# A change to a kernel

A Trainium2 kernel in raw Bass. Each change is traced through the code before it is run; then its result is given, and at the end why.

## The inputs

The reference program's inputs, by name, type and shape:

~~~text
L0_attn_hidden_states: float32 [8, 256, 256]
L0_attn_Wq: float32 [2048, 256]
L0_attn_Wk: float32 [2048, 256]
L0_attn_Wv: float32 [4096, 256]
L0_attn_Wo: float32 [256, 4096]
L0_attn_Wq_conv: float32 [2048, 128, 4]
L0_attn_bq_conv: float32 [2048]
L0_attn_Wk_conv: float32 [2048, 128, 4]
L0_attn_bk_conv: float32 [2048]
L0_attn_Wg: float32 [16, 256]
L0_attn_bg: float32 [16]
L0_attn_Wb: float32 [16, 256]
L0_attn_bb: float32 [16]
L0_ffn_gate_w: float32 [256, 7]
L0_ffn_expert_bias: float32 [7]
L0_ffn_shared_w1: float32 [1, 256, 256]
L0_ffn_shared_w2: float32 [1, 128, 256]
L0_ffn_routed_w1: float32 [7, 256, 256]
L0_ffn_routed_w2: float32 [7, 128, 256]
L1_attn_w_qkv: float32 [768, 256]
L1_attn_w_swiglu: float32 [2048, 256]
L1_attn_w_out: float32 [256, 1024]
L1_ffn_gate_w: float32 [8, 256]
L1_ffn_w1: float32 [8, 176, 256]
L1_ffn_w2: float32 [8, 176, 256]
L1_ffn_w3: float32 [8, 256, 176]
L1_ffn_sw1: float32 [352, 256]
L1_ffn_sw2: float32 [352, 256]
L1_ffn_sw3: float32 [256, 352]
L2_attn_wq: float32 [256, 256]
L2_attn_bq: float32 [256]
L2_attn_wk: float32 [256, 256]
L2_attn_bk: float32 [256]
L2_attn_wv: float32 [256, 256]
L2_attn_bv: float32 [256]
L2_attn_wo: float32 [256, 256]
L2_attn_bo: float32 [256]
L2_ffn_Wsh_up: float32 [2, 256, 128]
L2_ffn_Wsh_down: float32 [2, 128, 256]
L2_ffn_Wrt_up: float32 [16, 256, 128]
L2_ffn_Wrt_down: float32 [16, 128, 256]
L2_ffn_W_router: float32 [256, 16]
L3_attn_Wq: float32 [16, 256]
L3_attn_Wk: float32 [16, 256]
L3_attn_Wog: float32 [256, 256]
L3_attn_Wig: float32 [256, 256]
L3_attn_g_weight: float32 [256]
L3_ffn_W_router: float32 [8, 256]
L3_ffn_W_sgate: float32 [1, 256]
L3_ffn_Ws_gate_up: float32 [256, 1408]
L3_ffn_Ws_down: float32 [704, 256]
L3_ffn_We_gate_up: float32 [8, 256, 352]
L3_ffn_We_down: float32 [8, 176, 256]
~~~

## The kernel

This version passes the check below. Parts that the changes do not touch are left out, as marked.

~~~python
import concourse.bass as bass
from concourse import mybir
from contextlib import ExitStack
F32 = mybir.dt.float32
F32R = mybir.dt.float32r
BF16 = mybir.dt.bfloat16
I32 = mybir.dt.int32
F16 = mybir.dt.float16
ACT = mybir.ActivationFunctionType
ALU = mybir.AluOpType
AX = mybir.AxisListType
P = 128
B, S, D = 8, 256, 256
T = B * S
NT = T // P
KC = D // P
W = 512
NW = T // W
LN_EPS = 1e-5
L0_E, L0_F = 7, 128
L0_CAP = max(1, T // L0_E)
SHIFTS = (26, 22, 18, 14, 10, 6, 2, 0)
# ... lines 23 to 34 left out
PIECE = HEAD_COLS // PIECES
# ... lines 36 to 40 left out
NH, HD = 32, 8
# ... lines 42 to 45 left out
GK, GC = 16, 32
# ... lines 47 to 52 left out
        self.J, self.act, self.scale = J, act, scale
# ... lines 54 to 60 left out
        self.hid = F // self.HC
# ... lines 62 to 68 left out
        self.steps = NW * J
# ... lines 70 to 85 left out
        (self.pieces, self.steps, self.ln, self.tr, self.l0, self.moe, self.rt, self.added, self.blocks, self.xd, self.gates) = before
# ... lines 87 to 96 left out
EXPERTS = NW * L0_E
EARLY_UPS = 2 * len(SHIFTS) + NW
# ... lines 99 to 108 left out
def build(nc, d, out):
    with ExitStack() as ctx:
# ... lines 111 to 115 left out
        class Region:
            def __init__(self, lo, hi):
                self.hi, self.at = hi, lo
            def put(self, name, shape, dt=F32):
                t = nc.alloc_sbuf_tensor_at(name, shape, dt, offset=self.at)
                self.at += size_of(shape, dt)
                assert self.at <= self.hi, (name, self.at - self.hi)
                return t
        main = Region(-(-nc.sbuf_base // 64) * 64, nc.sbuf_usable_end)
        X = main.put('X', [P, NT, D])
        XTH = main.put('XTH', [P, KC, T], F32R)
        xtl = main.at
        XTL = main.put('XTL', [P, KC, T], F32R)
        RAW = main.put('RAW', [P, RAW_SLOTS, RAW_COLS])
        IDZ = main.put('IDZ', [P, S])
        TAB = main.put('TAB', [P, 2, P])
        ID, BLK, ONE = TAB[:, 0, :], TAB[0:112, 1, 0:112], TAB[0:112, 1, 112:113]
        ONE16 = main.put('ONE16', [P, 16])
        CSH = main.put('CSH', [112, len(SHIFTS)], I32)
        RWS = main.put('RWS', [P, 4, KC, 64], F32R)
        HALVES = main.put('HALVES', [32, 16])
        SEVEN = main.put('SEVEN', [P, 2 * NT], I32)
# ... lines 138 to 144 stand in the diff
        SD = main.put('SD', [P, 2 * NT])
        NB = main.put('NB', [P, NT])
        RS = main.put('RS', [P, 2 * NT])
        TRB = main.put('TRB', [P, 2, P], BF16)
        IOH = main.put('IOH', [P, P], F16)
        IDH = main.put('IDH', [P, NT], F16)
        M128 = main.put('M128', [P, NT])
        RST = main.put('RST', [P, 16, NT])
        W12 = main.put('W12', [P, 2, NT])
        SGT = main.put('SGT', [P, NT])
        POSI = main.put('POSI', [P, 2 * NT], I32)
        IDX = main.put('IDX', [P, NBP], I32)
        EBI = main.put('EBI', [1, NBP], I32)
        xn0 = main.at
        XN = main.put('XN', [P, NT, D])
        a0, a1 = main.at, nc.sbuf_usable_end
        r = Region(a0, a1)
        WH = r.put('WH', [P, FFNW], F32R)
        WL = r.put('WL', [P, FFNW], F32R)
        HID = r.put('HID', [P, L0_E, T])
        sc0 = r.at
        SC = r.put('SC', [112, T])
        sg0 = r.at
        SG = r.put('SG', [112, T], BF16)
# ... lines 169 to 171 left out
        SCW = Region(sg0, r.at).put('SCW', [P, NT, 112])
        CB = r.put('CB', [P, NT, 16])
        SM = r.put('SM', [P, 3, NT])
        LO, CAND, INC = (r.put(n, [112, 1], I32) for n in ('LO', 'CAND', 'INC'))
        CNT, FLG, NF = (r.put(n, [112, 1]) for n in ('CNT', 'FLG', 'NF'))
        LEAST = r.put('LEAST', [P, 8])
        LEFT = r.put('LEFT', [P, 8])
# ... lines 179 to 194 stand in the diff
        MCR = r.put('MCR', [P, 3 * P + 2 * NT + 16 * NT + 16])
        r = Region(xn0, a0)
        SGS = r.put('SGS', [P, 2, W])
        SHH = r.put('SHH', [P, 2, W], F32R)
# ... lines 199 to 201 left out
        MXG = Region(xn3, a0).put('MXG', [P, XGS, D])
        r = Region(a0, a1)
# ... lines 204 to 206 left out
        PRD = Region(r.at, a1).put('PRD', [P, 2, NT, 16])
# ... lines 208 to 213 left out
        r2 = Region(m0, a1)
# ... lines 215 to 329 left out
        r = Region(xtl, xtl + size_of([P, KC, T], F32R))
        GS2, SL, OB, GJ = (r.put(n, [P, 2, 2, D]) for n in ('GS2', 'SL', 'OB', 'GJ'))
        bank = [ctx.enter_context(nc.psum_tensor(f'bank{i}', [P, W], F32)) for i in range(8)]
        dgates = nc.dram_tensor('dgates', [2 * HK + 1, T], F32).ap()
        dxn = nc.dram_tensor('dxn', [T, D], F32).ap()
        dyo = nc.dram_tensor('dyo', [NBP * P, D], F32).ap()
        def sem(name):
            return ctx.enter_context(nc.semaphore(name))
# ... lines 338 to 341 left out
        w_ready = sem('w_ready')
        x_done = sem('x_done')
        dve_step = sem('dve_step')
# ... lines 345 to 352 stand in the diff
        xn_out, shared_added, half_added = sem('xn_out'), sem('shared_added'), sem('half_added')
        x_in = [sem(f'x_in{i}') for i in range(XGS)]
        y_out = [sem(f'y_out{i}') for i in range(3)]
# ... lines 356 to 359 left out
        up_done, act_done, prod_done, h_done = sem('up_done'), sem('act_done'), sem('prod_done'), sem('h_done')
        hh_done, h_ready, down_done = sem('hh_done'), sem('h_ready'), sem('down_done')
# ... lines 362 to 433 left out
        step = Steps()
        def f32(ap):
            return ap.bitcast(F32)
# ... lines 437 to 452 left out
        def front_moments(dve, st, g):
            tiles, part = tiles_of(g)
            if st.tailed:
                dve.wait_ge(x_done, st.xd - NT + GROUP * (g + 1))
# ... lines 457 to 462 left out
            nc.vector.tensor_scalar(VE[:, part], MV[:, part, 1], LN_EPS, None, ALU.add).then_inc(ln_var, 1)
# ... lines 464 to 466 left out
        def front_deviations(dve, st, g):
            part = tiles_of(g)[1]
            dve.wait_ge(ln_sd, GROUPS * st.ln + g + 1)
            step(nc.vector.reciprocal(RS[:, part], SD[:, part]))
            nc.vector.scalar_tensor_tensor(NB[:, part], MV[:, part, 0], -1.0, RS[:, part], ALU.mult, ALU.mult).then_inc(ln_rs, 1)
        def front_norm(act, st, g):
# ... lines 473 to 477 left out
            for t in tiles_of(g)[0]:
                nc.scalar.activation(rows_of(st, t), X[:, t, :], ACT.Identity, bias=NB[:, t:t + 1],
                                     scale=RS[:, t:t + 1]).then_inc(xn_ready, 1)
# ... lines 481 to 540 left out
        def pair_high(act, o, n, p):
            act.wait_ge(turned, n * HALF + p + 1)
            nc.scalar.activation(XTH[:, :, p * 2 * P:(p + 1) * 2 * P], o[:, :].rearrange('p (k t) -> p k t', k=KC),
                                 ACT.Copy).then_inc(xt_hi, 1)
        def pair_low(dve, o, n, p):
            dve.wait_ge(xt_hi, n * HALF + p + 1)
            part = slice(p * 2 * P, (p + 1) * 2 * P)
            nc.vector.tensor_tensor(XTL[:, :, part], o[:, :].rearrange('p (k t) -> p k t', k=KC), f32(XTH[:, :, part]),
                                    ALU.subtract).then_inc(xt_lo, 1)
# ... lines 550 to 561 left out
        def best_two(lo, hi, E):
            n = hi - lo
            le, rk, cb = LE[:, lo:hi, 0:E], RK[:, lo:hi, 0:E], CB[:, lo:hi, 0:E]
            most = SM[:, 2, lo:hi]
            wide = most.unsqueeze(2).to_broadcast([P, n, E])
            order = ORD[:, 0:E].unsqueeze(1).to_broadcast([P, n, E])
            for src, dst in ((le, rk), (cb, cb)):
                step(nc.vector.tensor_reduce(most, src, AX.X, ALU.max))
                step(nc.vector.tensor_tensor(dst, src, wide, ALU.is_ge))
                step(nc.vector.tensor_tensor(dst, dst, order, ALU.mult))
                step(nc.vector.tensor_reduce(most, dst, AX.X, ALU.max))
                step(nc.vector.tensor_tensor(dst, dst, wide, ALU.is_equal))
                if dst is rk:
                    step(nc.vector.scalar_tensor_tensor(cb, rk, -4.0, le, ALU.mult, ALU.add))
            step(nc.vector.tensor_tensor(rk, rk, cb, ALU.add))
# ... lines 577 to 583 stand in the diff
            last.then_inc(l0_turned, 1)
        def count0_tensor(pe, st, n):
            pe.wait_ge(flags, len(SHIFTS) * st.l0 + n + 1)
            nc.tensor.matmul(bank[4][0:112, 0:1], BLK, FLG[:, :], start=True, stop=True).then_inc(nflags, 1)
        def least0_tensor(pe, st):
            pe.wait_ge(l0_made, 6 * st.l0 + 4)
            nc.tensor.transpose(bank[5][:, 0:112], f32(LOW[:, :]), ID[0:112, 0:112]).then_inc(l0_turned, 1)
        def ranks0_tensor(pe, st):
            n = L0_E * NT
            pe.wait_ge(l0_made, 6 * st.l0 + 5)
# ... lines 594 to 620 stand in the diff
        def route0_vector(dve, st):
            dve.wait_ge(r_logits, HALF * (st.rt + 1))
            nc.vector.tensor_tensor(LG[:, :, 0:8], bank[4][:, 0:NT * 16].rearrange('p (t e) -> p t e', e=16)[:, :, 0:8],
                                    EB[:, :].unsqueeze(1).to_broadcast([P, NT, 8]), ALU.add).then_inc(l0_made, 1)
            dve.wait_ge(l0_sigmoid, st.l0 + 1)
            best_two(0, NT, L0_E)
            le, rk, cb = (t[:, :, 0:L0_E] for t in (LE, RK, CB))
            step(nc.vector.tensor_tensor(cb, le, rk, ALU.mult))
            step(nc.vector.tensor_scalar(rk, rk, 1.0, None, ALU.subtract))
            step(nc.vector.tensor_tensor(cb, cb, rk, ALU.add))
            for half in range(2):
                tiles = slice(8 * half, 8 * half + 8)
                nc.vector.tensor_copy(SCW[:, tiles, :].rearrange('p t (e r) -> p t e r', r=16),
# ... lines 634 to 640 stand in the diff
                                         accum_out=CNT[:, :]))
            nc.vector.tensor_scalar(FLG[:, :], CNT[:, :], float(L0_CAP), None, ALU.is_ge).then_inc(flags, 1)
        def search0_least(dve, st, n):
            dve.wait_ge(nflags, len(SHIFTS) * st.l0 + n + 1)
            step(nc.vector.tensor_scalar(NF[:, :], bank[4][0:112, 0:1], 1.0, 1.0, ALU.max, ALU.subtract))
            step(nc.vector.tensor_scalar(INC[:, :], NF[:, :], float(1 << SHIFTS[n]), None, ALU.mult))
# ... lines 647 to 667 stand in the diff
            step(nc.vector.tensor_tensor(flat(KEPT), flat(KEPT), total(1), ALU.subtract))
            step(nc.vector.tensor_tensor(flat(KEPT), flat(KEPT), total(2), ALU.add))
            product(EARLY_UPS + 1)
# ... lines 671 to 680 stand in the diff
            ff = st.f
            pe.wait_ge(w_ready, st.pieces + j + 1)
            for m in range(2):
                for k in range(KC):
# ... lines 685 to 687 left out
        def down_tensor(st, j, a, first, final, low=6):
            col = j * st.f.cols + st.f.cols - D
            for u in range(W // P):
                hid = slice(u * P, (u + 1) * P)
                last = mm3(bank[low + u // 2][:, (u % 2) * D:(u % 2 + 1) * D],
                           (HH[:, a, hid], HL[:, LOW_SLOT[a], hid]), (WH[:, col:col + D], WL[:, col:col + D]),
                           first and u % 2 == 0, final and u % 2 == 1)
            last.then_inc(down_done, 1)
        def round_tensor(pe, st, i):
            ff = st.f
            before = at(nc.tensor, i, ff.J, st.steps)
            for j in range(ff.J):
                up_tensor(pe, st, j, j % 2, at(nc.tensor, i, W, 0)).then_inc(up_done, 1)
                if j:
                    pe.wait_ge(h_ready, before + j)
# ... lines 703 to 705 left out
        def last_down(pe, st, count):
            pe.wait_ge(h_ready, count)
            down_tensor(st, st.f.J - 1, (st.f.J - 1) % 2, False, True)
        def round_scalar(act, st, i):
            ff = st.f
            before = at(nc.scalar, i, ff.J, st.steps)
            for j in range(ff.J):
                act.wait_ge(up_done, before + (j + 1))
                nc.scalar.activation(GS[:, j % 2, :], bank[j % 2][:, :], ff.act).then_inc(act_done, 1)
                if j >= 2:
                    act.wait_ge(down_done, before + (j - 1))
                act.wait_ge(h_done, before + (j + 1))
                nc.scalar.activation(HH[:, j % 2, :], HF[:, j % 2, :], ACT.Copy).then_inc(hh_done, 1)
        def round_vector(dve, st, i):
            ff = st.f
            before = at(nc.vector, i, ff.J, st.steps)
            for j in range(ff.J):
                a = j % 2
                dve.wait_ge(act_done, before + (j + 1))
                nc.vector.tensor_tensor(HF[:, a, :], GS[:, a, :], bank[2 + a][:, :], ALU.mult).then_inc(h_done, 1)
                if j == 0 and not isinstance(i, int):
                    dve.wait_ge(down_done, before)
                    add_result(st, nc.vector.snap(i * (W // P) - W // P)).then_inc(x_done, 1)
                if j >= 2:
                    dve.wait_ge(down_done, before + (j - 1))
                dve.wait_ge(hh_done, before + (j + 1))
                nc.vector.tensor_tensor(HL[:, LOW_SLOT[a], :], HF[:, a, :], f32(HH[:, a, :]), ALU.subtract).then_inc(h_ready, 1)
        def add_result(st, tile, low=6):
            for q in range(2):
                x = X[:, bass.ds(tile + 2 * q, 2), :]
                last = nc.vector.scalar_tensor_tensor(x, bank[low + q][:, :].rearrange('p (t d) -> p t d', t=2),
                                                      st.f.scale, x, ALU.mult, ALU.add)
            return last
        def rounds(eng, one_round, st):
            one_round(eng, st, 0)
            with eng.Fori(1, NW) as i:
                one_round(eng, st, i)
        def aft_tensor(pe, st):
            pe.wait_ge(xt_lo, st.tr * HALF)
            rounds(pe, round_tensor, st)
            last_down(pe, st, st.steps + NW * st.f.J)
        def aft_vector(dve, st):
            rounds(dve, round_vector, st)
# ... lines 749 to 755 stand in the diff
            front_tensor(pe, st)
            def up(s):
                w, j = (s, 0) if s < NW else expert_of(s - NW)
                if s >= 2:
                    pe.wait_ge(h_done, st.steps + s - 1)
                up_tensor(pe, st, j, s % 2, w * W).then_inc(up_done, 1)
            def shared_out(w):
                pe.wait_ge(h_ready, st.steps + w + 1)
# ... lines 764 to 787 stand in the diff
            up(2)
            scores0_tensor(pe, st, 1)
            up(3)
            for n in range(SEARCH):
                if n < NW:
                    shared_out(n)
                up(NW + 2 * n)
                up(NW + 2 * n + 1)
                count0_tensor(pe, st, n)
            up(EARLY_UPS)
            least0_tensor(pe, st)
# ... lines 799 to 815 stand in the diff
            route0_scalar(act, st)
            def silu(s):
                act.wait_ge(up_done, st.steps + s + 1)
                nc.scalar.activation(GS[:, s % 2, :], bank[s % 2][:, :], ACT.Silu).then_inc(act_done, 1)
            def shared_high(w):
                if w >= 2:
                    act.wait_ge(down_done, st.steps + w - 1)
                act.wait_ge(h_done, st.steps + w + 1)
                nc.scalar.activation(HH[:, w % 2, :], HF[:, w % 2, :], ACT.Copy).then_inc(hh_done, 1)
# ... lines 825 to 831 stand in the diff
            scores0_kept(act, st, 0, 0)
            shared_high(0)
            silu(2)
            scores0_kept(act, st, 1, 0)
            shared_high(1)
            silu(3)
            for n in range(SEARCH):
                if n < 2:
# ... lines 840 to 858 stand in the diff
            def product(s):
                w, j = (s, 0) if s < NW else expert_of(s - NW)
                o = HID[:, j - 1, w * W:(w + 1) * W] if j else HF[:, s % 2, :]
                dve.wait_ge(act_done, st.steps + s + 1)
                nc.vector.tensor_tensor(o, GS[:, s % 2, :], bank[2 + s % 2][:, :], ALU.mult).then_inc(h_done, 1)
            def shared_low(w):
                if w >= 2:
                    dve.wait_ge(down_done, st.steps + w - 1)
                dve.wait_ge(hh_done, st.steps + w + 1)
                nc.vector.tensor_tensor(HL[:, LOW_SLOT[w % 2], :], HF[:, w % 2, :], f32(HH[:, w % 2, :]), ALU.subtract).then_inc(h_ready, 1)
# ... lines 869 to 888 stand in the diff
            shared_low(0)
            scores0_kept(dve, st, 1, 1)
            shared_low(1)
            for n in range(SEARCH):
                if n:
                    product(NW - 1 + 2 * n)
                search0_flags(dve, st, n)
                if n == 0:
                    product(2)
                    product(3)
                product(NW + 2 * n)
# ... lines 900 to 903 left out
                search0_least(dve, st, n)
            product(EARLY_UPS - 1)
            keep0_flags(dve, st)
# ... lines 907 to 932 stand in the diff
        def slots_of(st, e_major, E):
            return bank[COUNT][:, e_major * 256:e_major * 256 + E * NT].rearrange('p (e t) -> p e t', t=NT)
        def moe_logits(pe, st, p):
# ... lines 936 to 949 left out
        def logits_high(act, st, p):
# ... lines 951 to 953 left out
            nc.scalar.activation(LGS[:, p % 2, :], bank[p % 2][0:32, 0:2 * P], ACT.Copy).then_inc(lg_sb, 1)
# ... lines 955 to 965 left out
        def shared_down(pe, st, s):
# ... lines 967 to 969 left out
            pe.wait_ge(h_ready, st.steps + s + 1)
            if j == 0 and st.added + w:
                pe.wait_ge(shared_added, st.added + w)
            for u in range(W // P):
                hid = slice(u * P, (u + 1) * P)
# ... lines 975 to 977 left out
            last.then_inc(down_done, 1)
# ... lines 979 to 991 left out
        def moe_tensor(pe, st):
# ... lines 993 to 1019 left out
            def up(b, col):
                n = st.blocks + b
                pe.wait_ge(b_xlo, n + 1)
                if b >= 2:
                    pe.wait_ge(b_hid, n - 1)
                for k in range(KC):
                    part = bass.ds(col + k * (m.piece if m.gated else P), F2)
                    x = slice(k * P, (k + 1) * P)
                    last = mm3(bank[UP_BANK[b % 2]][:, 0:F2], (GH[:, b % DEEP, x], GL[:, b % DEEP, x]), (MWH[:, part], MWL[:, part]),
                               k == 0, k == KC - 1)
                last.then_inc(b_up, 1)
# ... lines 1031 to 1039 left out
            def down(b, col):
# ... lines 1041 to 1044 left out
                for c in range(m.HC):
                    part = bass.ds(col + c * m.piece + (F2 if m.gated else KC * P), D)
# ... lines 1047 to 1087 left out
        def shared_scalar(act, st, s):
            a = s % 2
            act.wait_ge(up_done, st.steps + s + 1)
            nc.scalar.activation(SGS[:, a, :], bank[a][:, :], st.m.act).then_inc(act_done, 1)
            if st.m.gated:
                act.wait_ge(h_done, st.gates + s + 1)
            else:
                act.wait_ge(act_done, st.steps + s + 1)
            nc.scalar.activation(SHH[:, a, :], SGS[:, a, :], ACT.Copy).then_inc(hh_done, 1)
# ... lines 1097 to 1100 left out
        def pieces_high(act, st, lo, hi):
            for j in range(lo, hi):
# ... lines 1103 to 1105 left out
                nc.scalar.activation(MWH[:, at_:at_ + cols], RAW[:, n % RAW_SLOTS, 0:cols], ACT.Copy).then_inc(w_hi, 1)
        def moe_scalar(act, st):
# ... lines 1108 to 1113 left out
            if m.E + 1 == 9 and st.name == 'L3':
                nc.scalar.activation(SGT[:, :].unsqueeze(2), bank[LOGIT][:, 0:256].rearrange('p (t e) -> p t e', e=16)[:, :, 8:9], ACT.Sigmoid).then_inc(sg_done, 1)
                act.wait_ge(sg_done, st.moe - 3)
# ... lines 1117 to 1123 left out
            def high(b):
                act.wait_ge(b_turned, st.blocks + b + 1)
                nc.scalar.activation(GH[:, b % DEEP, :], bank[X_BANK[b % 2]][:, 0:D], ACT.Copy).then_inc(b_xhi, 1)
# ... lines 1127 to 1133 left out
            def hidden_high(b):
                n = st.blocks + b
                act.wait_ge(b_hturned, n + 1)
                nc.scalar.activation(HTH[0:m.hid, b % DEEP, 0:m.HC, :],
                                     bank[TURNED_BANK[b % 2]][0:m.hid, 0:m.HC * P].rearrange('p (c t) -> p c t', t=P),
                                     ACT.Copy).then_inc(b_hhi, 1)
# ... lines 1140 to 1146 left out
            if not m.gated:
                nc.scalar.sem_inc(b_act, m.blocks)
# ... lines 1149 to 1178 left out
        def moe_shift(dve, st):
# ... lines 1180 to 1183 left out
            nc.vector.tensor_tensor(ML1[:, :, 0:E], lg, MS[:, 0, :].unsqueeze(2).to_broadcast([P, NT, E]), ALU.subtract).then_inc(routed, 1)
# ... lines 1185 to 1222 left out
        def moe_hot(dve, st, c):
# ... lines 1224 to 1232 left out
            nc.vector.tensor_tensor(BHOT[:, c % 2, :, :], LOH[:, cols].unsqueeze(2).to_broadcast([P, CHUNK, P]),
                                    IOH[:, :].unsqueeze(1).to_broadcast([P, CHUNK, P]), ALU.is_equal).then_inc(r_hot, 1)
# ... lines 1235 to 1246 left out
        def shared_vector(dve, st, s):
            a = s % 2
            dve.wait_ge(act_done, st.steps + s + 1)
            if st.m.gated:
                nc.vector.tensor_tensor(SGS[:, a, :], SGS[:, a, :], bank[2 + a][:, :], ALU.mult).then_inc(h_done, 1)
            dve.wait_ge(hh_done, st.steps + s + 1)
            nc.vector.tensor_tensor(SHL[:, a, :], SGS[:, a, :], f32(SHH[:, a, :]), ALU.subtract).then_inc(h_ready, 1)
        def shared_add(dve, st, w):
            dve.wait_ge(down_done, st.steps + st.m.J * (w + 1))
# ... lines 1256 to 1266 left out
        def combine(dve, st, t):
            n = NT * st.moe + t
            x = X[:, t, :]
            if t % (W // P) == 0:
                dve.wait_ge(shared_added, st.added + t // (W // P) + 1)
# ... lines 1272 to 1278 left out
            last.then_inc(x_done, 1)
        def moe_vector(dve, st):
# ... lines 1281 to 1305 left out
            def low(b):
                n = st.blocks + b
                dve.wait_ge(b_xhi, n + 1)
                nc.vector.tensor_tensor(GL[:, b % DEEP, :], bank[X_BANK[b % 2]][:, 0:D], f32(GH[:, b % DEEP, :]),
                                        ALU.subtract).then_inc(b_xlo, 1)
            def product(b):
                dve.wait_ge(b_act, st.blocks + b + 1)
                nc.vector.tensor_tensor(HB[:, b % DEEP, 0:m.F], HB[:, b % DEEP, 0:m.F], bank[UP_BANK[b % 2]][:, m.F:2 * m.F], ALU.mult).then_inc(b_hid, 1)
            def hidden_low(b):
                dve.wait_ge(b_hhi, st.blocks + b + 1)
                nc.vector.tensor_tensor(HTL[0:m.hid, b % DEEP, 0:m.HC, :],
                                        bank[TURNED_BANK[b % 2]][0:m.hid, 0:m.HC * P].rearrange('p (c t) -> p c t', t=P),
                                        f32(HTH[0:m.hid, b % DEEP, 0:m.HC, :]), ALU.subtract).then_inc(b_hlo, 1)
# ... lines 1319 to 1353 left out
        def moe_pool(pool, st):
            m = st.m
            for j in range(m.pieces):
# ... lines 1357 to 1362 left out
                nc.gpsimd.tensor_tensor(MWL[:, at_:at_ + cols], RAW[:, n % RAW_SLOTS, 0:cols], f32(MWH[:, at_:at_ + cols]),
                                        ALU.subtract).then_inc(w_ready, 1)
# ... lines 1365 to 1375 left out
            for t in range(NT):
                if t >= YGS // 2:
                    pool.wait_ge(x_done, st.xd + t - YGS // 2 + 1)
# ... lines 1379 to 1590 left out
        def attn0_pool(pool, st):
            def piece_lo(parity, slot, split):
                part = slice(slot * PIECE, (slot + 1) * PIECE)
# ... lines 1594 to 1665 left out
        def attn1_scalar(act, st):
# ... lines 1667 to 1684 left out
            for t in range(NT):
                if t >= 4:
                    act.wait_ge(aft_pool, NT + 2 * (t - 4) + 2)
                nc.scalar.activation(WF[:, t % 4, D:2 * D], QKS[:, t, D:2 * D], ACT.Exp,
                                     scale=RS[:, 2 * t + 1:2 * t + 2]).then_inc(aft_act, 1)
# ... lines 1690 to 1745 left out
        def attn2_tensor(pe, st):
# ... lines 1747 to 1794 left out
            def batch(b, prev=True, new=True, following=True):
# ... lines 1796 to 1833 left out
                def output(t):
# ... lines 1835 to 1838 left out
                    for _ in range(1):
                        for c in range(KC):
                            part = slice(t * P, (t + 1) * P)
# ... lines 1842 to 1886 left out
        def attn2_scalar(act, st):
            def high(b, c):
# ... lines 1889 to 1896 left out
            def rows(b, g):
                act.wait_ge(rows_done, at(nc.scalar, b, NG, g + 1))
                nc.scalar.activation(QKX[:, g, :, :], bank[0][:, :].rearrange('p (m t) -> p m t', m=2), ACT.Copy).then_inc(rows_sb, 1)
            def result(c, count):
                act.wait_ge(o_norm, count)
                nc.scalar.activation(OTH[:, c, :], ON[:, c, :], ACT.Copy).then_inc(o_hi, 1)
# ... lines 1903 to 1939 left out
        def attn2_vector(dve, st):
            def low(b, c):
                dve.wait_ge(qk_high, at(nc.vector, b, 4, 2 + 2 * c))
                for m in range(2):
                    nc.vector.scalar_tensor_tensor(QKL[:, m, c, :], bank[1][:, m * S:(m + 1) * S], ABIAS[:, m, c:c + 1],
                                                   f32(QKH[:, m, c, :]), ALU.add, ALU.subtract).then_inc(qk_low, 1)
# ... lines 1946 to 1958 left out
            def batch(b, prev=True, new=True, following=True):
                n0 = at(nc.vector, b, NH, 0)
                def mask(h):
                    for n, part in enumerate((slice(0, P), slice(P, TRI))):
                        last = nc.vector.tensor_tensor_reduce(out=SX[:, h % RING2, part], in0=bank[4 + h % 2][:, part], in1=FMASK[:, part],
                                                              scale=-float(HD) ** -0.5, scalar=3e38, op0=ALU.add, op1=ALU.min,
# ... lines 1965 to 1971 left out
                for u in range(NH // 2 if new else 8):
# ... lines 1973 to 1982 left out
                    for n in (2 * u, 2 * u + 1):
# ... lines 1984 to 1989 left out
                        if prev and n == 15:
                            dve.wait_ge(o_done, at(nc.vector, b, 1, 0))
                            dve.wait_ge(x_done, at(nc.vector, b, 1, st.xd - 1))
                            nc.vector.tensor_tensor(YO[:, :, :], bank[1][:, :].rearrange('p (t d) -> p t d', t=2),
                                                    BO[:, :].unsqueeze(1).to_broadcast([P, 2, D]), ALU.add).then_inc(o_bias, 1)
# ... lines 1995 to 2013 left out
        def attn2_sync(sp, st):
            for t, name in ((ABIAS, 'abias'), (FMASK, 'fmask'), (REPR, 'rep')):
                sp.dma_start(t[tuple([slice(None)] * len(t.shape))], d[name]).then_inc(ld_c, 16)
            sp.dma_start(BO[:, :], d['bo'].to_broadcast([P, D])).then_inc(ld_c, 16)
        SCORE_BANKS = (4, 5, 6, 7, 0, 1)
        def attn2_pool(pool, st):
# ... lines 2020 to 2029 left out
            def spread_sums(c, count):
                heads = slice(c * HPC, (c + 1) * HPC)
                pool.wait_ge(o_rd, count)
                nc.gpsimd.tensor_tensor(RDX[:, :, c * P:(c + 1) * P].rearrange('p t (h d) -> p t h d', d=HD),
                                        RD[:, :, heads].unsqueeze(3).to_broadcast([P, 2, HPC, HD]),
                                        ONE16[:, 0:HD].unsqueeze(1).unsqueeze(1).to_broadcast([P, 2, HPC, HD]), ALU.mult).then_inc(sums_wide, 1)
            def result_low(c, count):
                pool.wait_ge(o_hi, count)
                nc.gpsimd.tensor_tensor(OTL[:, c, :], ON[:, c, :], f32(OTH[:, c, :]), ALU.subtract).then_inc(o_lo, 1)
            def batch(b, prev=True, new=True):
# ... lines 2040 to 2045 left out
                if prev:
# ... lines 2047 to 2049 left out
                    nc.gpsimd.tensor_tensor(x, x, YO[:, :, :], ALU.add).then_inc(x_done, 1)
# ... lines 2051 to 2059 left out
        def attn3_tensor(pe, st):
# ... lines 2061 to 2089 left out
            with pe.Fori(0, B // 2) as i:
# ... lines 2091 to 2103 left out
                for a in range(2):
                    pe.wait_ge(go_lo, two + (a + 1))
                    pe.wait_ge(gg_sum, two + (a + 1))
                    for t in range(2):
                        for c in range(KC):
                            part = slice(t * P, (t + 1) * P)
# ... lines 2110 to 2112 left out
        def attn3_scalar(act, st):
            for n in range(POOL_PIECES, 10):
                slot = st.pieces + n
                act.wait_ge(raw_in[slot % RAW_SLOTS], 16 * (slot // RAW_SLOTS + 1))
                nc.scalar.activation(GWH[:, n, :], RAW[:, slot % RAW_SLOTS, 0:512], ACT.Copy).then_inc(gw_hi, 1)
# ... lines 2118 to 2120 left out
            nc.scalar.activation(GA[:, :], GKS[:, :], ACT.Sigmoid, scale=-1.0).then_inc(ga_sb, 1)
            nc.scalar.activation(GQ[:, :], bank[0][:, 0:S], ACT.Silu).then_inc(gq_sb, 1)
            for n in range(HALF):
                act.wait_ge(xg_done, n + 1)
                nc.scalar.activation(XG[:, 2 * n:2 * n + 2, :], bank[2 + n % 2][:, :].rearrange('p (t d) -> p t d', t=2),
                                     ACT.Copy).then_inc(xg_kept, 1)
            with act.Fori(0, B // 2) as i:
                two = nc.scalar.snap(i * 2)
                for a in range(2):
                    act.wait_ge(os_done, two + (a + 1))
                    act.wait_ge(go_done, two + (a + 1))
                    nc.scalar.activation(OB[:, a, :, :], bank[a][:, :].rearrange('p (t d) -> p t d', t=2), ACT.Copy).then_inc(go_kept, 1)
                for a in range(2):
                    act.wait_ge(go_turned, two + (a + 1))
                    nc.scalar.activation(GTH[:, a, :, :], bank[2 + a][:, :].rearrange('p (c t) -> p c t', c=KC), ACT.Copy).then_inc(go_hi, 1)
# ... lines 2136 to 2145 left out
        def attn3_vector(dve, st):
            dve.wait_ge(w_ready, st.pieces + POOL_PIECES)
            for n in range(POOL_PIECES, 10):
                dve.wait_ge(gw_hi, n - POOL_PIECES + 1)
                nc.vector.tensor_tensor(GWL[:, n, :], RAW[:, (st.pieces + n) % RAW_SLOTS, 0:512], f32(GWH[:, n, :]),
                                        ALU.subtract).then_inc(w_ready, 1)
            nc.vector.sem_inc(w_hi, 10 - POOL_PIECES)
            nc.vector.sem_inc(gg_sum, 2)
            nc.vector.sem_inc(os_done, 2)
            step(nc.vector.memset(KCH[:, :, :], 0.0))
            dve.wait_ge(ga_sb, 1)
            for c in range(NGC):
                part = slice(c * GC, (c + 1) * GC)
# ... lines 2159 to 2172 left out
            nc.vector.sem_inc(kch_ready, 1)
            for r, o in enumerate(SCORE_BANKS):
                dve.wait_ge(gs_done, r + 1)
                nc.vector.tensor_tensor(ATA[:, 2 * r:2 * r + 2, :, :], bank[o][:, :].rearrange('p (n b t) -> p n b t', n=2, b=B),
                                        TMASK[:, 2 * r * GC:2 * (r + 1) * GC].rearrange('p (n t) -> p n t', n=2).unsqueeze(2)
                                        .to_broadcast([P, 2, B, GC]), ALU.mult).then_inc(gs_masked, 1)
            dve.wait_ge(gs_masked, len(SCORE_BANKS))
            with dve.Fori(0, B // 2) as i:
# ... lines 2181 to 2184 left out
                for a in range(2):
                    dve.wait_ge(go_hi, two + (a + 1))
                    nc.vector.tensor_tensor(GTL[:, a, :, :], bank[2 + a][:, :].rearrange('p (c t) -> p c t', c=KC), f32(GTH[:, a, :, :]),
                                            ALU.subtract).then_inc(go_lo, 1)
# ... lines 2189 to 2202 left out
            nc.vector.sem_inc(mean_sq, 1)
            dve.wait_ge(root, 3)
            step(nc.vector.reciprocal(RS[:, 0:NT], SD[:, 0:NT]))
            for t in range(NT):
                nc.vector.scalar_tensor_tensor(X[:, t, :], OS[:, t, :], RS[:, t:t + 1], X[:, t, :], ALU.mult, ALU.add).then_inc(x_done, 1)
        def attn3_sync(sp, st):
            sp.dma_start(GMASK[:, :], d['gmask']).then_inc(ld_c, 16)
            sp.dma_start(TMASK[:, :], d['tmask']).then_inc(ld_c, 16)
            sp.dma_start(GG[:, :], d['gg'].to_broadcast([P, D])).then_inc(ld_c, 16)
# ... lines 2212 to 2219 left out
        def _(sp):
            sp.dma_start(X[:, :, :], d['x'].rearrange('(t p) d -> p t d', p=P)).then_inc(ld_x, 16)
# ... lines 2222 to 2225 left out
            sp.dma_start(EB[:, :], d['ebias'].to_broadcast([P, 8])).then_inc(ld_c, 16)
            sp.dma_start(ORD[:, :], d['order'].to_broadcast([P, 16])).then_inc(ld_c, 16)
            sp.dma_start(MCR[:, :], d['moec']).then_inc(ld_c, 16)
            for st in stages:
# ... lines 2230 to 2233 left out
                if st.kind.startswith('attn') and st.xd:
                    sp.wait_ge(x_done, st.xd)
# ... lines 2236 to 2246 left out
            for g in range(GROUPS):
                sp.wait_ge(x_done, xd - NT + GROUP * (g + 1))
                sp.dma_start(out[g * W:(g + 1) * W, :].rearrange('(t p) d -> p t d', p=P), X[:, tiles_of(g)[1], :]).then_inc(st_out, 16)
            sp.wait_ge(st_out, 16 * GROUPS)
        def split_pieces(pool, st, count, cols, hi, lo):
            for j in range(count):
# ... lines 2253 to 2257 left out
                nc.gpsimd.tensor_tensor(lo(j), slot, f32(hi(j)), ALU.subtract).then_inc(w_ready, 1)
        @block.gpsimd
        def _(pool):
            for st in stages:
                if st.xd:
                    pool.wait_ge(x_done, st.xd)
# ... lines 2264 to 2272 left out
                    split_pieces(pool, st, POOL_PIECES, 512, lambda j: GWH[:, j, :], lambda j: GWL[:, j, :])
                if st.name == 'AFT':
                    pool.wait_ge(aft_rows, 2 * NT + NT)
                if st.kind == 'ffn':
# ... lines 2277 to 2282 stand in the diff
            for st in stages:
                if st.name == 'L0':
                    l0_tensor(pe, st)
                if st.name == 'AFT':
# ... lines 2287 to 2319 left out
        def _(dve):
            dve.wait_ge(ld_c, 112)
            nc.vector.tensor_copy(TRB[:, :, :], MCR[:, 0:2 * P].rearrange('p (n m) -> p n m', n=2)).then_inc(consts, 1)
            nc.vector.tensor_copy(IOH[:, :], MCR[:, 2 * P:3 * P]).then_inc(consts, 1)
            nc.vector.tensor_copy(IDH[:, :], MCR[:, 3 * P:3 * P + NT])
            nc.vector.tensor_copy(M128[:, :], MCR[:, 3 * P + NT:3 * P + 2 * NT])
# ... lines 2326 to 2332 stand in the diff
                nc.vector.memset(SIZES[:, 2 * m.router + 1:2 * m.router + 2], float(m.base))
            nc.vector.memset(RWS[:, :, :, 48:64].bitcast(F32), 0.0)
            nc.vector.tensor_copy(RWS[:, :, :, 0:16], RWR[:, :, :, :]).then_inc(consts, 1)
            dve.wait_ge(consts, 3)
            nc.vector.tensor_copy(RWS[:, :, :, 32:48], RWR[:, :, :, :])
            nc.vector.tensor_tensor(RWS[:, :, :, 16:32], RWR[:, :, :, :], f32(RWS[:, :, :, 0:16]), ALU.subtract).then_inc(consts, 1)
            dve.wait_ge(ld_x, 16)
            for st in stages:
                if st.xd:
                    dve.wait_ge(x_done, st.xd)
                if st.name == 'L0':
# ... lines 2344 to 2454 left out
~~~

## The check

Each version is built for the chip and then run in the instruction-level simulator with its race detector on. The run must end, and the outputs must be finite and agree with the reference within bounds. A version can fail by a data race, a semaphore race, a deadlock, NaN or inf, wrong values, a read of memory that it has not written, or a refusal by the build. The simulator fills memory that was never written with NaN and refuses most reads of bytes that still belong to an earlier tile. The race detector takes semaphore waits and drains, with what follows from them, as order. Queue order serves between TensorE's matmuls and transposes, except in the row-tile case below; on another engine it does not order a compute instruction's write after an earlier compute instruction's read, whatever the distance. It also counts as data races, when nothing orders them, two engines on one PSUM bank and 32-partition quadrant, reads included; two matmuls from different row tiles of one tiling mode into one bank and quadrant; and two Pool instructions in which different Q7 cores both read or both write the same 16 partitions, the cores being counted from each operand's start partition. A wait on an engine's compute instruction covers its earlier compute instructions. Most reads of SBUF or PSUM bytes last written under another tensor's name are refused, padding included.

## Change 1, to the kernel above

~~~diff
--- before.py
+++ after.py
@@ -138,7 +138,6 @@
         SIZES = main.put('SIZES', [P, 8])
         EB = main.put('EB', [P, 8])
         ORD = main.put('ORD', [P, 16])
-        HALR = main.put('HALR', [32, 16], F32R)
         ST6 = main.put('ST6', [P, NT, 6])
         MV = main.put('MV', [P, NT, 2])
         VE = main.put('VE', [P, 2 * NT])
@@ -179,16 +178,13 @@
         EQ = r.put('EQ', [P, 2, L0_E, NT], BF16)
         LOW = r.put('LOW', [112, P], I32)
         r = Region(sc0, a1)
-        CT = r.put('CT', [32, T], F32R)
         KEPT = r.put('KEPT', [P, L0_E, NT])
         KW = r.put('KW', [P, L0_E, NT])
-        CTI = r.put('CTI', [P, NT, 32], F32R)
-        HOTS = r.put('HOTS', [32, L0_E, P], F32R)
         r = Region(xn0, a0)
         GS = r.put('GS', [P, 2, W])
         HH = r.put('HH', [P, 3, W], F32R)
         HL = r.put('HL', [P, 3, W], F32R)
-        HF = Region(xn0 + 8 * W * 4 // 2, a0).put('HF', [P, 2, W])
+        HF = Region(xn0 + 4 * W * 4, a0).put('HF', [P, 2, W])
         LOW_SLOT = (1, 2, 0)
         r = Region(xn0, a0)
         RWR = r.put('RWR', [P, 4, KC, 16])
@@ -345,8 +341,8 @@
         ln_var, ln_sd, ln_rs = sem('ln_var'), sem('ln_sd'), sem('ln_rs')
         xn_ready, turned, xt_hi, xt_lo = sem('xn_ready'), sem('turned'), sem('xt_hi'), sem('xt_lo')
         logits, lg_sb = sem('logits'), sem('lg_sb')
-        l0_made, l0_sigmoid, l0_turned, l0_copied, comb_on, sg_done = (sem(n) for n in (
-            'l0_made', 'l0_sigmoid', 'l0_turned', 'l0_copied', 'comb_on', 'sg_done'))
+        l0_made, l0_sigmoid, l0_turned, l0_copied, sg_done = (sem(n) for n in (
+            'l0_made', 'l0_sigmoid', 'l0_turned', 'l0_copied', 'sg_done'))
         shared_done = sem('shared_done')
         r_logits, routed, r_exp, r_prefix, r_hot, r_hot_read = (sem(n) for n in (
             'r_logits', 'routed', 'r_exp', 'r_prefix', 'r_hot', 'r_hot_read'))
@@ -577,7 +573,7 @@
         def scores0_tensor(pe, st, half):
             pe.wait_ge(l0_made, 6 * st.l0 + 2 + half)
             if half:
-                pe.wait_ge(l0_copied, 8 * st.l0 + 2)
+                pe.wait_ge(l0_copied, 4 * st.l0 + 2)
             for t in range(8):
                 last = nc.tensor.transpose(bank[4 + t // 4][0:112, (t % 4) * P:(t % 4 + 1) * P],
                                            SCW[:, 8 * half + t, :], ID)
@@ -594,27 +590,13 @@
             nc.tensor.matmul(bank[5][:, 2 * n:3 * n], TRB[:, 0, :], EQ[:, 1, :, :].rearrange('p e t -> p (e t)'), start=True, stop=True)
             nc.tensor.matmul(bank[5][:, 0:2 * n], TRB[:, 1, :], EQ[:, :, :, :].rearrange('p c e t -> p (c e t)'),
                              start=True, stop=True).then_inc(l0_turned, 1)
-        def kept0_tensor(pe, st, half):
-            pe.wait_ge(l0_made, 6 * st.l0 + 6)
-            if half:
-                pe.wait_ge(l0_copied, 8 * st.l0 + 6)
-            for t in range(8):
-                last = nc.tensor.transpose(bank[4 + t // 4][0:32, (t % 4) * P:(t % 4 + 1) * P], f32(CTI[:, 8 * half + t, :]), ID)
-            last.then_inc(l0_turned, 1)
         def scores0_kept(eng, st, half, q):
-            eng.wait_ge(l0_turned, 6 * st.l0 + half + 1)
+            eng.wait_ge(l0_turned, 4 * st.l0 + half + 1)
             part = SC[:, (2 * half + q) * W:(2 * half + q + 1) * W]
             if q == 0:
                 nc.scalar.activation(part, bank[4][0:112, :], ACT.Copy).then_inc(l0_copied, 1)
             else:
                 nc.vector.tensor_copy(part, bank[5][0:112, :]).then_inc(l0_copied, 1)
-        def kept0_kept(eng, st, half, q):
-            eng.wait_ge(l0_turned, 6 * st.l0 + 4 + half + 1)
-            part = CT[:, (2 * half + q) * W:(2 * half + q + 1) * W]
-            if q == 0:
-                nc.scalar.activation(part, bank[4][0:32, :], ACT.Copy).then_inc(l0_copied, 1)
-            else:
-                nc.vector.tensor_copy(part, bank[5][0:32, :]).then_inc(l0_copied, 1)
         def route0_scalar(act, st):
             act.wait_ge(l0_made, 6 * st.l0 + 1)
             nc.scalar.activation(LE[:, :, 0:8], LG[:, :, 0:8], ACT.Sigmoid).then_inc(l0_sigmoid, 1)
@@ -634,7 +616,7 @@
                                       CB[:, tiles, 0:L0_E].unsqueeze(3).to_broadcast([P, 8, L0_E, 16])).then_inc(l0_made, 1)
         def search0_flags(dve, st, n):
             if n == 0:
-                dve.wait_ge(l0_copied, 8 * st.l0 + 4)
+                dve.wait_ge(l0_copied, 4 * st.l0 + 4)
                 step(nc.vector.memset(LO[:, :], 0))
             step(nc.vector.tensor_tensor(CAND[:, :], LO[:, :], CSH[:, n:n + 1], ALU.bitwise_or))
             step(nc.vector.tensor_scalar(SG[:, :], SC[:, :], f32(CAND[:, :]), None, ALU.is_ge, ALU.add,
@@ -647,21 +629,19 @@
             step(nc.vector.tensor_tensor(LO[:, :], LO[:, :], INC[:, :], ALU.bitwise_or))
             if n == len(SHIFTS) - 1:
                 nc.vector.tensor_copy(LOW[:, :], LO[:, :].to_broadcast([112, P])).then_inc(l0_made, 1)
-                step(nc.vector.tensor_copy(HOTS[:, :, :], HALR[:, 0:L0_E].unsqueeze(2).to_broadcast([32, L0_E, P])))
         def keep0_flags(dve, st):
             score = CB[:, :, 0:L0_E].rearrange('p t e -> p e t')
             least = LEAST[:, 0:L0_E].unsqueeze(2).to_broadcast([P, L0_E, NT])
-            dve.wait_ge(l0_turned, 6 * st.l0 + 3)
+            dve.wait_ge(l0_turned, 4 * st.l0 + 3)
             step(nc.vector.tensor_copy(LEAST[:, 0:L0_E].unsqueeze(2), bank[5][:, 0:112].rearrange('p (e r) -> p e r', r=16)[:, :, 0:1]))
             nc.vector.tensor_tensor(EQ[:, 0, :, :], score, least, ALU.is_gt)
-            step(nc.vector.memset(CTI[:, :, :].bitcast(F32), 0.0))
             nc.vector.tensor_tensor(EQ[:, 1, :, :], score, least, ALU.is_equal).then_inc(l0_made, 1)
         def keep0_weights(dve, st, product):
             n = L0_E * NT
             total = lambda c: bank[5][:, c * n:(c + 1) * n]
             by_e = lambda ap: ap.rearrange('p (e t) -> p e t', t=NT)
             flat = lambda t: t[:, :, :].rearrange('p e t -> p (e t)')
-            dve.wait_ge(l0_turned, 6 * st.l0 + 4)
+            dve.wait_ge(l0_turned, 4 * st.l0 + 4)
             step(nc.vector.tensor_reduce(LEFT[:, 0:L0_E], by_e(total(0)), AX.X, ALU.add))
             step(nc.vector.tensor_scalar(LEFT[:, 0:L0_E], LEFT[:, 0:L0_E], -1.0, float(L0_CAP), ALU.mult, ALU.add))
             step(nc.vector.tensor_tensor_scan(flat(KEPT), RST[:, 0:L0_E, :].rearrange('p e t -> p (e t)'), total(1), 0.0, ALU.mult, ALU.add))
@@ -671,10 +651,8 @@
             step(nc.vector.tensor_tensor(KEPT[:, :, :], LEFT[:, 0:L0_E].unsqueeze(2).to_broadcast([P, L0_E, NT]), KEPT[:, :, :], ALU.is_gt))
             step(nc.vector.tensor_tensor(KEPT[:, :, :], KEPT[:, :, :], EQ[:, 1, :, :], ALU.mult))
             step(nc.vector.tensor_tensor(KEPT[:, :, :], KEPT[:, :, :], EQ[:, 0, :, :], ALU.add))
-            step(nc.vector.tensor_tensor(KW[:, :, :], KEPT[:, :, :], CB[:, :, 0:L0_E].rearrange('p t e -> p e t'), ALU.mult))
-            high = CTI[:, :, 0:L0_E].rearrange('p t e -> p e t')
-            step(nc.vector.tensor_copy(high, KW[:, :, :]))
-            nc.vector.tensor_tensor(CTI[:, :, 16:16 + L0_E].rearrange('p t e -> p e t'), KW[:, :, :], f32(high), ALU.subtract).then_inc(l0_made, 1)
+            nc.vector.scalar_tensor_tensor(KW[:, :, :], KEPT[:, :, :], st.f.scale, CB[:, :, 0:L0_E].rearrange('p t e -> p e t'),
+                                           ALU.mult, ALU.mult).then_inc(l0_made, 1)
         def at(eng, b, scale, plus):
             return b * scale + plus if isinstance(b, int) else eng.snap(b * scale + plus)
         def up_tensor(pe, st, j, a, tok):
@@ -749,7 +727,7 @@
             dve.wait_ge(down_done, st.steps + NW * st.f.J)
             add_result(st, T // P - W // P).then_inc(x_done, 1)
         SEARCH = len(SHIFTS)
-        WINDOW_BANKS = (6, 0, 6, 2)
+        PAIR_BANKS = (6, 4)
         def expert_of(x):
             return x // L0_E, 1 + x % L0_E
         def l0_tensor(pe, st):
@@ -764,24 +742,16 @@
                 if w:
                     pe.wait_ge(shared_done, NW * st.l0 + w)
                 down_tensor(st, 0, w % 2, True, True)
-            def comb(i):
-                w, j = expert_of(i)
-                if i == 0:
-                    pe.wait_ge(l0_copied, 8 * (st.l0 + 1))
-                if i >= 2:
-                    pe.wait_ge(prod_done, EXPERTS * st.l0 + i - 1)
-                nc.tensor.matmul(bank[4 + i % 2][:, :], HOTS[:, j - 1, :], CT[:, w * W:(w + 1) * W],
-                                 start=True, stop=True).then_inc(comb_on, 1)
             def down(i):
                 w, j = expert_of(i)
                 if i == 0:
                     pe.wait_ge(shared_done, NW * (st.l0 + 1))
-                elif j == 1 and w >= 2 and WINDOW_BANKS[w] == WINDOW_BANKS[w - 2]:
-                    pe.wait_ge(x_done, st.xd + w - 1)
-                elif j == 1:
-                    pe.wait_ge(h_done, st.steps + NW + EXPERTS)
+                if i == 1:
+                    pe.wait_ge(l0_made, 6 * (st.l0 + 1))
+                if i >= 2:
+                    pe.wait_ge(prod_done, EXPERTS * st.l0 + i - 1)
                 pe.wait_ge(h_ready, st.steps + NW + i + 1)
-                down_tensor(st, j, i % 3, j == 1, j == L0_E, WINDOW_BANKS[w])
+                down_tensor(st, j, i % 3, True, True, PAIR_BANKS[i % 2])
             up(0)
             up(1)
             scores0_tensor(pe, st, 0)
@@ -799,17 +769,9 @@
             up(EARLY_UPS + 1)
             ranks0_tensor(pe, st)
             up(EARLY_UPS + 2)
-            kept0_tensor(pe, st, 0)
-            up(EARLY_UPS + 3)
-            kept0_tensor(pe, st, 1)
-            up(EARLY_UPS + 4)
-            for i in range(3):
-                comb(i)
             for i in range(EXPERTS):
-                if i + 3 < EXPERTS:
-                    comb(i + 3)
-                if EARLY_UPS + 5 + i < NW + EXPERTS:
-                    up(EARLY_UPS + 5 + i)
+                if EARLY_UPS + 3 + i < NW + EXPERTS:
+                    up(EARLY_UPS + 3 + i)
                 down(i)
         def l0_scalar(act, st):
             front_scalar(act, st)
@@ -825,7 +787,7 @@
             def high(i):
                 w, j = expert_of(i)
                 act.wait_ge(down_done, st.steps + NW + max(i - 2, 0))
-                act.wait_ge(prod_done, EXPERTS * st.l0 + i + 1)
+                act.wait_ge(h_done, st.steps + NW + i + 1)
                 nc.scalar.activation(HH[:, i % 3, :], HID[:, j - 1, w * W:(w + 1) * W], ACT.Copy).then_inc(hh_done, 1)
             silu(0)
             silu(1)
@@ -840,19 +802,24 @@
                     shared_high(n + 2)
                 silu(NW + 2 * n)
                 silu(NW + 2 * n + 1)
-            for s in range(EARLY_UPS, EARLY_UPS + 3):
-                silu(s)
-            kept0_kept(act, st, 0, 0)
-            silu(EARLY_UPS + 3)
-            kept0_kept(act, st, 1, 0)
-            silu(EARLY_UPS + 4)
+            silu(EARLY_UPS)
+            silu(EARLY_UPS + 1)
             high(0)
             high(1)
+            silu(EARLY_UPS + 2)
             for i in range(EXPERTS):
                 if i + 2 < EXPERTS:
                     high(i + 2)
-                if EARLY_UPS + 5 + i < NW + EXPERTS:
-                    silu(EARLY_UPS + 5 + i)
+                if EARLY_UPS + 3 + i < NW + EXPERTS:
+                    silu(EARLY_UPS + 3 + i)
+        def l0_pool(pool, st):
+            for i in range(EXPERTS):
+                w, j = expert_of(i)
+                pool.wait_ge(h_ready, st.steps + NW + i)
+                pool.wait_ge(down_done, st.steps + NW + max(i - 2, 0))
+                pool.wait_ge(hh_done, st.steps + NW + i + 1)
+                nc.gpsimd.tensor_tensor(HL[:, LOW_SLOT[i % 3], :], HID[:, j - 1, w * W:(w + 1) * W], f32(HH[:, i % 3, :]),
+                                        ALU.subtract).then_inc(h_ready, 1)
         def l0_vector(dve, st):
             front_vector(dve, st)
             route0_vector(dve, st)
@@ -869,20 +836,17 @@
             def shared_in(w):
                 dve.wait_ge(down_done, st.steps + w + 1)
                 add_result(st, w * (W // P)).then_inc(shared_done, 1)
-            def weighted(i):
+            def added(i):
                 w, j = expert_of(i)
-                dve.wait_ge(comb_on, EXPERTS * st.l0 + i + 1)
-                hid = HID[:, j - 1, w * W:(w + 1) * W]
-                nc.vector.tensor_tensor(hid, hid, bank[4 + i % 2][:, :], ALU.mult).then_inc(prod_done, 1)
-            def low(i):
-                w, j = expert_of(i)
-                dve.wait_ge(down_done, st.steps + NW + max(i - 2, 0))
-                dve.wait_ge(hh_done, st.steps + NW + i + 1)
-                nc.vector.tensor_tensor(HL[:, LOW_SLOT[i % 3], :], HID[:, j - 1, w * W:(w + 1) * W], f32(HH[:, i % 3, :]),
-                                        ALU.subtract).then_inc(h_ready, 1)
-            def window_in(w):
-                dve.wait_ge(down_done, st.steps + NW + L0_E * (w + 1))
-                add_result(st, w * (W // P), WINDOW_BANKS[w]).then_inc(x_done, 1)
+                dve.wait_ge(down_done, st.steps + NW + i + 1)
+                for u in range(W // P):
+                    t = w * (W // P) + u
+                    last = nc.vector.scalar_tensor_tensor(X[:, t, :], bank[PAIR_BANKS[i % 2] + u // 2][:, (u % 2) * D:(u % 2 + 1) * D],
+                                                          KW[:, j - 1, t:t + 1], X[:, t, :], ALU.mult, ALU.add)
+                last.then_inc(prod_done, 1)
+                dve.wait_ge(prod_done, EXPERTS * st.l0 + i + 1)
+                if j == L0_E:
+                    nc.vector.sem_inc(x_done, 1)
             product(0)
             product(1)
             scores0_kept(dve, st, 0, 1)
@@ -907,26 +871,12 @@
             product(EARLY_UPS)
             keep0_weights(dve, st, product)
             product(EARLY_UPS + 2)
-            kept0_kept(dve, st, 0, 1)
-            product(EARLY_UPS + 3)
-            kept0_kept(dve, st, 1, 1)
             dve.wait_ge(shared_done, NW * (st.l0 + 1))
-            weighted(0)
-            weighted(1)
-            product(EARLY_UPS + 4)
-            weighted(2)
-            low(0)
-            low(1)
+            dve.wait_ge(l0_made, 6 * (st.l0 + 1))
             for i in range(EXPERTS):
-                if i + 3 < EXPERTS:
-                    weighted(i + 3)
-                if i + 2 < EXPERTS:
-                    low(i + 2)
-                if EARLY_UPS + 5 + i < NW + EXPERTS:
-                    product(EARLY_UPS + 5 + i)
-                if i and i % L0_E == 0:
-                    window_in(i // L0_E - 1)
-            window_in(NW - 1)
+                added(i)
+                if EARLY_UPS + 3 + i < NW + EXPERTS:
+                    product(EARLY_UPS + 3 + i)
         LOGIT, COUNT = 4, 5
         INDEX_COL = 256
         X_BANK, UP_BANK, TURNED_BANK, DOWN_BANK = (2, 4), (0, 1), (3, 6), (5, 7)
@@ -2277,6 +2227,8 @@
                     cols = st.f.cols
                     split_pieces(pool, st, st.f.J, cols, lambda j: WH[:, j * cols:(j + 1) * cols],
                                  lambda j: WL[:, j * cols:(j + 1) * cols])
+                if st.name == 'L0':
+                    l0_pool(pool, st)
         @block.tensor
         def _(pe):
             pe.wait_ge(ld_c, 112)
@@ -2326,7 +2278,6 @@
             nc.vector.tensor_copy(RST[:, :, :].rearrange('p e t -> p (e t)'), MCR[:, 3 * P + 2 * NT:3 * P + 2 * NT + 16 * NT])
             nc.vector.memset(ONE16[:, :], 1.0)
             nc.vector.tensor_copy(HALVES[:, :], MCR[0:32, 3 * P + 2 * NT + 16 * NT:])
-            nc.vector.tensor_copy(HALR[:, :], MCR[0:32, 3 * P + 2 * NT + 16 * NT:])
             nc.vector.memset(SEVEN[:, :], 7)
             for m in MOES.values():
                 nc.vector.memset(SIZES[:, 2 * m.router:2 * m.router + 1], float(m.ecols))
~~~

### Trace

1. Hunks in order.
   - HALR goes; later `main` tensors move.
   - CT, CTI and HOTS go, so KEPT and KW start at `sc0`. HF's offset is rewritten.
   - `comb_on` goes. `l0_copied` and `l0_turned` bases become 4 per stage.
   - kept0_tensor, kept0_kept, the HOTS copy and the CTI memset go. KW becomes one scalar_tensor_tensor that carries `l0_made`.
   - WINDOW_BANKS becomes PAIR_BANKS (6, 4). comb goes and `down` gets new waits.
   - ACT: `high` waits on `h_done`, and the silu order changes.
   - l0_pool is new and writes HL, incrementing `h_ready`.
   - DVE: weighted, low and window_in become `added`, with `prod_done` and `x_done`.
   - The Pool block calls l0_pool, and the HALR copy goes.

2. Addresses. HF was at `8 * W * 4 // 2` = 8192 and is now at `4 * W * 4` = 8192, so it has not moved. GS is 0..4096, HH 4096..10240, HL 10240..16384. HF[0] (8192..10240) is therefore HH slot 2, and HF[1] is HL slot 0. The new KEPT and KW are 7*16*4 = 448 bytes each, at sc0..sc0+896, inside SC rather than after CT. Main space only shrinks.

3. Does KEPT overwrite SC while it is being read? SC's last reader is search0_flags(7), which increments `flags` after it. count0_tensor, nflags, LOW, least0 and ranks0 follow, and keep0_weights begins with `dve.wait_ge(l0_turned, 6→4 * st.l0 + 4)`. That chain orders the write. The scan fills all 112 columns of KEPT before any read, and the KW instruction fills all of KW. SCW starts at sg0, beyond these bytes.

4. Counts. `l0_made`: LG 1, SCW halves 3, LOW 4, EQ 5, KW 6, so `6 * (st.l0 + 1)` is exactly the KW write. `l0_turned`: two scores, least, ranks = 4, and the waits use 1, 2, 3, 4. `l0_copied`: two engines by two halves = 4, matching search0_flags. The removed HALR copy carried no `consts` increment, so `consts` 3 stands.

5. Ordering of KW inside keep0_weights: each KEPT update is inside `step(...)`, and CB is older. KW = KEPT * scale * CB, and `added` computes bank * KW + X, so the scale formerly applied by add_result is applied once. The weight now multiplies after the down matmul instead of before; these are linear, so values agree. For `added`, in0 is PSUM, the scalar a [P,1] fp32 SBUF column, and in1 X in SBUF: one PSUM tensor input, as the Trainium skill's PSUM page requires of a VectorE instruction.

6. PSUM for `down`. i=0: banks 6, 7 after `shared_done` NW, meaning DVE has read the last shared result. i=1: banks 4, 5 after `l0_made` 6; the last bank 5 reads (total(1), total(2)) precede KW, and bank 4's last NF read is earlier. i=2: banks 6, 7 after `prod_done` 1, which added(0) raises on its fourth instruction. i=27: banks 4, 5 after `prod_done` 26, added(25). Up banks are 0 to 3, disjoint. Each bank takes two column groups: u even has start, u odd has none. The Trainium skill's PSUM page says the start clears the bits of the whole bank in those quadrants, so the odd group overwrites. Safe.

7. l0_pool operands: HID, HH as F32 and HL are all in SBUF from partition 0, so Pool's lack of PSUM access does not matter and each Q7 core stays in its own 16 partitions. HID readiness: `hh_done` i+1 follows high(i), which waited `h_done` steps+NW+i+1. DVE products run s = 0,1,2,3,4, then 5,6, ... 17,18, then 19, 20, 21, 22, then 23+i, in order, so that count means product(4+i).

8. Can the HF alias be hit? high(2) writes HH slot 2 and Pool i=2 writes HL slot 0. Both wait `down_done` steps+NW+max(0,0), all four shared downs. Each shared down waited `h_ready` of its shared_low, which waited the matching shared_high, so both HF readers are finished. Slot reuse: i=3 waits NW+1, down(0) complete; i=27 waits NW+25, down(24) complete. LOW_SLOT gives 1, 2, 0 for i%3, consistently in Pool and down_tensor.

9. Could two engines on `h_ready` make a semaphore race? DVE makes 4 increments. Pool's first instruction waits for NW, so no Pool increment can satisfy a shared wait of at most 4. Later each Pool trip waits for its own previous count. Next-stage DVE increments come after `x_done`, which follows down(27) and hence every Pool increment. Total is 32, as `steps` needs.

10. Deadlock. ACT: silu(20), silu(21), high(0), high(1), silu(22), high(2), silu(23), high(3)... PE: up(22), up(23), down(0), up(24), down(1)... DVE: product(22), added(0), product(23), added(1).
    - up(23) needs product(21), which sits inside keep0_weights.
    - down(0) needs Pool 0, hence high(0), which needs only product(4) and the shared downs. added(0) follows.
    - high(3) needs down(0), then silu(24). up(25) needs product(23), which comes after added(0). down(2) needs added(0).
    - Middle, i=8: up(31) needs product(29), issued after added(6), which needs down(6), already issued.
    - Last: high(27) needs product(31) and down(24). down(27) needs Pool 27 and added(25). All run forward.
    - Pool reaches l0_pool after split_pieces; its inner lines are left out, but the splitting precedes the consumers as before.

11. X. added(i) touches four tiles, then waits `prod_done` i+1, so the next expert's read of the same tiles follows a completed write. added(0) follows `shared_done` NW. Does `nc.vector.sem_inc(x_done, 1)` fire early? The Trainium skill's PSUM page warns that sequencer increments are no completion signal, but the wait on `prod_done` just before it covers the completed writes. j == 7 occurs four times, the same four `x_done` increments as window_in gave.

12. End of stage: DVE's last bank read is banks 4, 5 by added(27), where it used to be 2, 3. The next front starts on DVE after this and feeds PE through its norms. Any earlier PE write there lies in left-out lines. Removed names (`comb_on`, HOTS, CT, CTI, HALR, WINDOW_BANKS) do not appear in the remaining printed code.

13. Weighing: no step reached a fault. The riskiest new access is Pool's HL slot 0 write over HF[1], closed by `pool.wait_ge(down_done, st.steps + NW + max(i - 2, 0))`. The forecast is a pass, the remaining doubt being in left-out lines.

Verdict before the run: it passes the check (chance of passing: 86 in 100).

### Result

The version passed the check.

## Why change 1 passed

A near version failed with a data race:

~~~text
RaceCondition: Single-core race (core 0)
READ(KW_102) without proper synchronization with prior op WRITE(KW_102) which is DVE instruction #186, but this READ is only synchronized with DVE instructions through #185.
Prior Instruction I-31835 : DVE TensorScalarPtr wait:S[dve_step]>=77 out=[dt.float32@KW_102_set:[[112, 128], [1, 112]]] in=[dt.float32@KEPT_101_set:[[112, 128], [1, 112]], 0.5, dt.float32@CB_89_set:[[256, 128], [1, 7], [16, 16]]] op0=AluOpType.mult reverse0=False op1=AluOpType.mult reverse1=False apply_transpose=False is_tensor_scalar_addr=False is_scalar_tensor_tensor=True is_tensor_tensor_scan=False negate_second_output=False  update:S[l0_made]++1
[cut]
~~~

From that version to this one:

~~~diff
--- before.py
+++ after.py
@@ -873,4 +873,5 @@
             product(EARLY_UPS + 2)
             dve.wait_ge(shared_done, NW * (st.l0 + 1))
+            dve.wait_ge(l0_made, 6 * (st.l0 + 1))
             for i in range(EXPERTS):
                 added(i)
~~~

The place that breaks in the near version is the new DVE reader of KW. The last line of `keep0_weights` writes KW and increments `l0_made`. `added(0)` then uses `KW[:, j - 1, t:t + 1]` as its scalar on the same engine. The write is not wrapped in `step(...)`, so only a later wait can order the two; the check's rules count waits and drains as order, not DVE queue position.

The other waits do not cover it for the first trip. `down(0)` waits on `shared_done` and `h_ready`. The `up(23)` before it needs only product(21), which is issued inside `keep0_weights` ahead of the KW write. PE's own `pe.wait_ge(l0_made, 6 * (st.l0 + 1))` applies at `i == 1`, too late for `added(0)`.

`dve.wait_ge(l0_made, 6 * (st.l0 + 1))` before the loop closes it: the KW write is the sixth increment. The near version lacks only that line. Its message names the KW write, DVE #186 with `S[l0_made]++1`, and a READ of KW synchronized only through #185. The reader is cut off; it is likely `added(0)`.

On a chip (not run): the Trainium skill's VectorE page reports stale scalar reads between consecutive DVE operations, removed by one intervening operation. product(22) intervenes here, so harm is unclear.

The trace in hindsight. The forecast was right, but the trace did not close the risk that the near version exposes. Step 4 shows that `l0_made` 6 is the KW write, and step 6 applies it only to PE's reuse of banks 4 and 5. Step 5 orders KW's inputs and checks operand legality, yet no step asks what orders the KW write before `added(0)` on DVE, and the new DVE wait is not quoted.

Step 13 says "The riskiest new access is Pool's HL slot 0 write" and passes over the KW read, on which the near version failed. The recounted addresses, semaphore totals and trips in steps 2 to 11 hold. Steps 10 (split_pieces) and 12 (next stage) rested partly on left-out lines; the pass settles both for the simulator.

To carry over. When a per-partition scalar written by one DVE instruction gains a DVE reader, find the wait that covers the write before the first reading trip; a wait that another engine makes one trip later does not cover it.
